# A change to a kernel

A Trainium2 kernel in raw Bass. Each change is traced through the code before it is run; then its result is given, and at the end why.

## The inputs

From the reference program:

~~~python
kernel_name = 'mk_adaln_d1_jaxref_r4_f00bca'
_drawn_inputs = setup_inputs
def setup_inputs(seed: int=0):
    np.random.seed(seed)
    _w = jnp.asarray
    def _L0_attn_setup():
        import jax, jax.numpy as jnp
        import numpy as np
        EPS = 1e-08
        def _combine(c1, c2):
            a1, b1 = c1
            a2, b2 = c2
            return (a1 * a2, a2 * b1 + b2)
        key = jax.random.key(seed)
        ks = jax.random.split(key, 5)
        B, S, D = (4, 512, 256)
        H = 2 * D
        x = jax.random.normal(ks[0], (B, S, D), dtype=jnp.float32)
        rms_scale = jnp.ones((D,), dtype=jnp.float32)
        split_scale = jax.random.uniform(ks[1], (D,), dtype=jnp.float32)
        W_K = jax.random.normal(ks[2], (D, H), dtype=jnp.float32) * D ** (-0.5)
        W_ugg = jax.random.normal(ks[3], (D, 3 * H), dtype=jnp.float32) * D ** (-0.5)
        W_out = jax.random.normal(ks[4], (H, D), dtype=jnp.float32) * H ** (-0.5)
        return {'x': x, 'rms_scale': rms_scale, 'split_scale': split_scale, 'W_K': W_K, 'W_ugg': W_ugg, 'W_out': W_out}
    _L0_attn_in = _L0_attn_setup()
    def _L0_ffn_setup():
        import jax, jax.numpy as jnp
        import numpy as np
        N_EMBED = 256
        FFN_HIDDEN = 1024
        NUM_EXPERTS = 8
        TOP_K = 2
        key = jax.random.key(seed)
        ks = jax.random.split(key, 8)
        d, f, E = (N_EMBED, FFN_HIDDEN, NUM_EXPERTS)
        s_d = 1.0 / np.sqrt(d)
        s_f = 1.0 / np.sqrt(f)
        return {'x': jax.random.normal(ks[0], (2, 512, d), dtype=jnp.float32), 'Wg': jax.random.uniform(ks[1], (d, E), jnp.float32, -s_d, s_d), 'bg': jax.random.uniform(ks[2], (E,), jnp.float32, -s_d, s_d), 'W1': jax.random.uniform(ks[3], (E, d, f), jnp.float32, -s_d, s_d), 'b1': jax.random.uniform(ks[4], (E, f), jnp.float32, -s_d, s_d), 'W2': jax.random.uniform(ks[5], (E, f, d), jnp.float32, -s_f, s_f), 'b2': jax.random.uniform(ks[6], (E, d), jnp.float32, -s_f, s_f)}
    _L0_ffn_in = _L0_ffn_setup()
    _L0_c = _w((lambda *s: np.random.randn(*s).astype(np.float32) * 0.05)(4, 256))
    _L0_wmod = _w((lambda *s: np.random.randn(*s).astype(np.float32) * 0.05)(256, 6 * 256) * 256 ** (-0.5))
    _d = {'L0_attn_x': _L0_attn_in['x'], 'L0_attn_rms_scale': _L0_attn_in['rms_scale'], 'L0_attn_split_scale': _L0_attn_in['split_scale'], 'L0_attn_W_K': _L0_attn_in['W_K'], 'L0_attn_W_ugg': _L0_attn_in['W_ugg'], 'L0_attn_W_out': _L0_attn_in['W_out'], 'L0_ffn_Wg': _L0_ffn_in['Wg'], 'L0_ffn_bg': _L0_ffn_in['bg'], 'L0_ffn_W1': _L0_ffn_in['W1'], 'L0_ffn_b1': _L0_ffn_in['b1'], 'L0_ffn_W2': _L0_ffn_in['W2'], 'L0_ffn_b2': _L0_ffn_in['b2'], 'L0_c': _L0_c, 'L0_wmod': _L0_wmod}
    _x0 = _d['L0_attn_x']
    _d['L0_attn_x'] = jax.random.normal(jax.random.fold_in(jax.random.key(seed), 1), (4, 1024, 256), dtype=_x0.dtype)
    del _x0
    return _d
def setup_inputs(seed=0):
    import zlib
    import numpy as np
    out = dict(_drawn_inputs(seed))
    spreads = {'L0_attn_rms_scale': (1.0, 0.6)}
    factors = {'L0_attn_split_scale': 4.433,
     'L0_attn_W_K': 8.0,
     'L0_ffn_bg': 8.0,
     'L0_ffn_b1': 25.42,
     'L0_ffn_b2': 8.0}
    for name, (base, spread) in spreads.items():
        noise = np.random.default_rng([zlib.crc32(name.encode()), seed]).standard_normal(out[name].shape)
        drawn = base * np.exp(spread * noise) if base else spread * noise
        out[name] = jnp.asarray(drawn.astype(out[name].dtype))
    for name, factor in factors.items():
        out[name] = (out[name] * factor).astype(out[name].dtype)
    return out
~~~

## The kernel

This version passes the check below. Parts that the changes do not touch are left out, as marked.

~~~python
from contextlib import ExitStack
import concourse.bass as bass
from concourse import mybir
F32 = mybir.dt.float32
F32R = mybir.dt.float32r
BF16 = mybir.dt.bfloat16
I32 = mybir.dt.int32
ALU = mybir.AluOpType
ACT = mybir.ActivationFunctionType
AX = mybir.AxisListType.X
D = 256
H = 512
E = 8
FF = 1024
NF = FF // 128
T = 512
TE = 256
MW = 8
DW = D + MW
NG = 8
NB = 4
# ... lines 22 to 27 stand in the diff
    "x_loaded0", "x_loaded1", "x_loaded2", "wk_loaded", "wugg_loaded", "wout_loaded", "wmod_loaded", "wmod2_loaded",
    "vec_loaded", "gate_loaded", "b2_loaded0", "b2_loaded1", "const_made", "iota_made", "vec_turned", "vec_copied", "c_sigmoid",
    "c_silu", "scale_made", "mod_made", "mod0_copied", "mod_copied", "mod_guarded", "mod_written", "mod_loaded0",
    "mod_loaded1", "mod_loaded2", "zero_made", "pads_zeroed", "w_high", "w_low", "wout_gated", "b1_copied",
    "x_stats", "x_scaled", "h_ready", "h_squared", "rms_ready", "xn_ready", "xn_turned", "xn_high", "xn_low",
# ... lines 33 to 39 stand in the diff
    "rows_turned", "rows_high", "rows_low", "layer1_done", "gelu_done", "hidden_low", "layer2_done", "y_taken",
    "y_ready", "y_sent0", "y_sent1", "dve_a", "dve_b", "dve_c", "act_own", "pool_own",
)
def build(nc, x, rms, split, W_K, W_ugg, W_out, Wg, bg, W1, b1, W2, b2, c, wmod, out):
    x_rows = x.rearrange("b s d -> (b s) d")
    out_rows = out.rearrange("b s d -> (b s) d")
    Xd = nc.dram_tensor("disp_x", (E * CAP + E * 256, DW), F32, kind="Internal").ap()
# ... lines 47 to 50 left out
    with ExitStack() as ctx:
        def sb(stack, name, shape, dt=F32):
            return stack.enter_context(nc.sbuf_tensor(name, shape, dt))
# ... lines 54 to 68 left out
        ioi = sb(ctx, "ioi", [128, 210], I32)
# ... lines 70 to 81 left out
        rt = sb(ctx, "rt", [128, 4, 4, E])
# ... lines 83 to 86 left out
        pos = sb(ctx, "pos", [128, 2, 4 * NG], I32)
# ... lines 88 to 92 left out
        prei = sb(ctx, "prei", [128, 2, E], I32)
# ... lines 94 to 100 stand in the diff
        kf = sb(ctx, "kf", [128, E])
        kf3 = sb(ctx, "kf3", [128, 4])
        nmint = sb(ctx, "nmint", [128, E], I32)
        tp = [ctx.enter_context(nc.psum_tensor(f"tp{i}", [128, 512], F32)) for i in range(2)]
        mm = [ctx.enter_context(nc.psum_tensor(f"mm{i}", [128, 512], F32)) for i in range(4)]
# ... lines 106 to 124 left out
        with ExitStack() as p2:
            SH = [None, None]
            SL = [None, None]
            for i in range(2):
                SH[i] = sb(p2, f"SH{i}", [128, 4096], F32R)
                SL[i] = sb(p2, f"SL{i}", [128, 4096], F32R)
            xin = sb(p2, "xin", [128, 2, DW])
            xm = sb(p2, "xm", [128, 2, MW])
            tokb = sb(p2, "tokb", [128, 2], I32)
            wsl = sb(p2, "wsl", [128, 3, 2, 2])
            wB = sb(p2, "wB", [128, 2])
            nom = sb(p2, "nom", [128, 2])
# ... lines 137 to 143 stand in the diff
            ytmp = sb(p2, "ytmp", [128, 2, D])
            tokn = sb(p2, "tokn", [128, 2], I32)
            b1T = sb(p2, "b1T", [128, E * NF])
# ... lines 147 to 162 left out
        S = {name: ctx.enter_context(nc.semaphore("s_" + name)) for name in SEMAPHORES}
        own = {"dve_a": 0, "dve_b": 0, "dve_c": 0, "act_own": 0, "pool_own": 0}
# ... lines 165 to 167 left out
        def bc(ap, j):
            return ap.unsqueeze(1).to_broadcast([128, j, ap.shape[-1]])
# ... lines 170 to 179 left out
        def weave(*chains):
            live = list(chains)
            while live:
                for chain in list(live):
                    if next(chain, "done") == "done":
                        live.remove(chain)
# ... lines 186 to 202 left out
        def split_low(e, n, q):
            r = slice(q * 512, (q + 1) * 512)
            e.wait_ge(S["split_high1" if q < 4 else "split_high2"], 4 * n + q % 4 + 1)
            e.tensor_tensor(SL[n % 2][:, r], wraw[n % 2][:, r], SH[n % 2][:, r].bitcast(F32), ALU.subtract)\
                .then_inc(S["split_low1" if q < 5 else "split_low2"], 1)
        def split_done(e, n):
            e.wait_ge(S["split_low1"], 5 * (n + 1))
# ... lines 210 to 215 left out
        def count_of(e, rs, n):
            k, half = (e.alloc_register(f"{name}{n}") for name in ("tiles", "half"))
# ... lines 218 to 222 left out
        def more_tiles(e, rs, n, tile):
            k, half = count_of(e, rs, n)
            with e.Fori(0, k):
                tile(False, 2)
            with e.If_ne(half, 0):
                tile(False, 1)
# ... lines 229 to 231 left out
        def counter(e, engine, names):
            rl = {k: e.alloc_register(f"{engine}_{k}") for k in names}
            for r in rl.values():
                e.reg_mov(r, 0)
            def due(name, by):
                e.reg_add(rl[name], rl[name], by)
                e.wait_ge(S[name], rl[name])
                if engine in ("pool", "sp"):
                    e.sem_inc(S["tick_" + engine], 1)
            return rl, due
# ... lines 242 to 245 left out
        def sp_program(e):
# ... lines 247 to 278 left out
            for n in range(E):
                e.dma_start(Xd[n * CAP:n * CAP + 128, :], zfill).then_inc(S["pads_zeroed"], 16)
# ... lines 281 to 295 left out
            e.wait_ge(S["sent0"], 16 * 8 * 4)
# ... lines 297 to 302 left out
            r_pos, r_at, r_last = (e.alloc_register("sp_" + k) for k in ("pos", "at", "last"))
            rl, due = counter(e, "sp", ("rows_turned", "meta_copied"))
            def load(rows_of):
                due("rows_turned", 2)
# ... lines 307 to 321 stand in the diff
            e.sem_inc(S["meta_copied"], 1)
            for n in range(E):
                if n == 1:
                    e.wait_ge(S["pads_done"], 1)
                if n:
                    e.reg_load(r_last, nmint[0:1, n:n + 1])
                e.reg_mov(r_pos, 0)
                def rows_of(j):
                    e.reg_alu(r_at, r_pos, r_last, ALU.min)
# ... lines 331 to 337 stand in the diff
                        e.wait_ge(S["x2_scaled_last"], 1)
# ... lines 339 to 342 left out
                        e.reg_load(r_last, nmint[0:1, n:n + 1])
                    if first and n + 2 < E:
                        split_done(e, n)
                        load_w1(n + 2)
# ... lines 347 to 355 stand in the diff
                    load_w2(n + 2)
            load(lambda j: Xd[0:128, :])
        def pool_program(e):
# ... lines 359 to 371 left out
            e.iota(ioi[:, 32:64].rearrange("p (j e) -> p j e", j=4), [[0, 4], [CAP, E]], base=0,
                   channel_multiplier=0).then_inc(S["iota_made"], 1)
            e.iota(ioi[:, 64:176].rearrange("p (e m) -> p e m", e=E), [[0, E], [TE, 14]], base=2 * TE,
                   channel_multiplier=0).then_inc(S["iota_made"], 1)
            e.iota(ioi[:, 176:178], [[128, 2]], base=-127, channel_multiplier=1).then_inc(S["iota_made"], 1)
            e.iota(ioi[:, 180:196].rearrange("p (j e) -> p j e", j=2), [[128, 2], [256, E]], base=E * CAP,
                   channel_multiplier=1).then_inc(S["iota_made"], 1)
            for i in range(E // 2):
                e.memset(p32[:, :, i], float(32 ** i)).then_inc(S["iota_made"], 1)
# ... lines 381 to 384 left out
            e.iota(prem[:, :, 4].bitcast(I32), [[128, 2]], base=0, channel_multiplier=1).then_inc(S["meta_made"], 1)
            e.iota(prem[:, :, 5].bitcast(I32), [[0, 2]], base=5, channel_multiplier=0).then_inc(S["meta_made"], 1)
# ... lines 387 to 429 left out
            def ln2_modulate(g):
# ... lines 431 to 434 left out
                if g + 1 < NG - 1:
# ... lines 436 to 446 stand in the diff
                                             in_=h2all[:, j, :], in_offset=None).then_inc(S[name], 16)
            for g in range(NG):
# ... lines 449 to 468 left out
                if g >= 2:
# ... lines 470 to 475 stand in the diff
            send(g, 1)
            rl, due = counter(e, "pool", ("y_ready", "meta_copied", "y_sent0", "y_sent1", "gb_loaded"))
            e.wait_ge(S["counts_ready"], 2)
            ks = counts_of(e)
            def gather():
                due("meta_copied", 1)
                for j in range(2):
                    e.indirect_dma_start(out=gbr[:, j, :], out_offset=None, in_=modd.rearrange("b (n d) -> (b n) d", d=D),
                                         in_offset=bass.IndirectOffsetOnAxis(ap=xm[:, j, 5:6].bitcast(I32), axis=0))\
                        .then_inc(S["gb_loaded"], 16)
            def add(j):
                e.indirect_dma_start(out=out_rows, out_offset=bass.IndirectOffsetOnAxis(ap=tokb[:, j:j + 1], axis=0),
                                     in_=ysb[:, j, :], in_offset=None, compute_op=ALU.add)\
                    .then_inc(S["y_sent1" if j else "y_sent0"], 16)
            e.wait_ge(S["x2_stored0"], 16 * (NG // 2))
            e.wait_ge(S["x2_stored1"], 16 * (NG // 2))
            e.reg_mov(rl["meta_copied"], 1)
            gather()
            e.wait_ge(S["pad_places"], 2)
            e.wait_ge(S["few_ready"], 1)
            r_few = e.alloc_register("pool_few")
            e.reg_load(r_few, few[0:1, 0:1])
# ... lines 498 to 501 left out
            e.sem_inc(S["pads_done"], 1)
# ... lines 503 to 508 stand in the diff
                    if not (first and n == 0):
                        due("y_sent0", 0)
                        due("y_sent1", 0)
                    add(0)
                    if parts == 2:
                        due("y_ready", 1)
                    gather()
                    if parts == 2:
                        due("y_sent0", 16)
                        add(1)
                        e.reg_add(rl["y_sent1"], rl["y_sent1"], 16)
                    else:
                        e.reg_add(rl["y_sent0"], rl["y_sent0"], 16)
                tiles(e, ks, n, tile)
            due("gb_loaded", 32)
# ... lines 524 to 529 stand in the diff
                e.wait_ge(S["scale_made"], 1)
                e.activation(WH[:, k, cols], wat[:, k, cols], ACT.Copy, scale=sv[:, k:k + 1]).then_inc(S["w_high"], 1)
            def mod_rows(n):
                e.wait_ge(S["mod_made"], n + 3)
                e.activation(modr[:, n * 512:(n + 1) * 512], mm[n][0:NB, :], ACT.Copy).then_inc(S["mod_copied"], 1)
            def ln1_scale(g):
                e.wait_ge(S["x_stats"], g + 1)
                past(e, "x2_ready", g - 3)
                for j in range(4):
                    i = e.activation(hb[:, g % 4, j, :], xb[:, g % 3, j, :], ACT.Identity,
                                     scale=rsn[:, g % 2, 0, j:j + 1], bias=rsn[:, g % 2, 1, j:j + 1])
# ... lines 541 to 559 left out
            def gates_in(g, hc):
# ... lines 561 to 565 left out
                e.activation(kb[:, hc, 1:T + 1], mm[0][:, :], ACT.Sigmoid).then_inc(S["k_ready"], 1)
                e.wait_ge(S["main_done"], 4 * n + 2)
                past(e, "u_gated", n - 1)
                e.activation(sgi[:, n % 2, :], mm[1][:, :], ACT.Sigmoid).then_inc(S["in_gated"], 1)
            def gate_out(g, hc):
                n = 4 * g + hc
                e.wait_ge(S["main_done"], 4 * n + 4)
                e.activation(mm[3][:, :], mm[3][:, :], ACT.Sigmoid).then_inc(S["out_gated"], 1)
# ... lines 574 to 581 left out
            def ln2_scale(g):
                e.wait_ge(S["x2_stats"], g + 1)
                e.wait_ge(S["pads_zeroed"], 16 * E)
                for j in range(4) if g < NG - 1 else range(2, 4):
                    scale, bias = (rsn2[:, g % 2, q, j:j + 1] for q in range(2))
# ... lines 587 to 650 left out
            gate_sigmoid(g - 1)
# ... lines 652 to 664 stand in the diff
            e.activation(b1T[:, :], vT[:, 0:64], ACT.Copy).then_inc(S["b1_copied"], 1)
            ks = []
            e.wait_ge(S["b1_copied"], 1)
            for n in range(E):
                def tile(first, parts):
# ... lines 670 to 680 stand in the diff
                    part()
                    if first and n == 0:
                        e.wait_ge(S["counts_ready"], 2)
# ... lines 684 to 689 stand in the diff
                e.wait_ge(S["w_low"], 4)
# ... lines 691 to 693 left out
                for q in range(2 * part, 2 * part + 2):
# ... lines 695 to 697 left out
                    for k in range(2):
                        for t, (a, b) in enumerate(((WH, xh), (WH, xl), (WL, xh))):
                            i = e.matmul(mm[q][:, :], a[:, k, c0:c0 + 128], b[:, g % 2, k, :],
# ... lines 701 to 705 left out
            def turn_xn(g):
# ... lines 707 to 709 left out
                past(e, "ranks_read", g - 2)
# ... lines 711 to 741 left out
            def logits(g):
                e.wait_ge(S["h2t_copied"], 2 * g + 2)
                e.wait_ge(S["gate_loaded"], 32)
                if g >= NG - 2:
                    e.wait_ge(S["k_ready"], 4 * NG)
                    e.wait_ge(S["chosen"], g)
# ... lines 748 to 753 left out
            def rank(g):
                e.wait_ge(S["chosen"], g + 1)
# ... lines 756 to 758 left out
                if g >= NG - 2:
                    e.wait_ge(S["in_gated"], 4 * NG)
                    e.wait_ge(S["ranks_read"], g)
# ... lines 762 to 766 left out
                e.matmul(o, ones[:, :], bc(csum[:, :], 4), start=False, stop=True,
                         skip_group_check=True).then_inc(S["ranked"], 1)
# ... lines 769 to 816 left out
            e.wait_ge(S["x2_ready"], NG)
# ... lines 818 to 831 stand in the diff
            for n in range(E):
                s = n % 2
                w1h, w1l = (t[s][:, 0:2048].rearrange("p (c n) -> p c n", c=2) for t in (SH, SL))
                w2h, w2l = (t[s][:, 2048:4096].rearrange("p (c n) -> p c n", c=NF) for t in (SH, SL))
                if n == 0:
                    e.wait_ge(S["split_low1"], 5)
                    e.wait_ge(S["ranks_read"], NG)
# ... lines 839 to 845 stand in the diff
                                         start=(k == 0 and t == 0), stop=(k == 1 and t == 2))
                    i.then_inc(S["layer1_done"], 1)
# ... lines 848 to 854 stand in the diff
                                         start=(f == 0 and j == 0 and t == 0), stop=(f == NF - 1 and t == 2),
                                         skip_group_check=True)
                    i.then_inc(S["layer2_done"], 1)
                def tile(first, parts):
                    due("rows_low", 2)
                    for f in range(NF):
                        layer1(f, parts)
                        if first and n == 0 and f == 4:
                            e.wait_ge(S["split_low2"], 3)
                        if f >= 4:
                            layer2(f - 4, parts)
                    layer2(NF - 4, parts)
                    if first and n == 0:
                        e.wait_ge(S["counts_ready"], 2)
                        ks.extend(counts_of(e))
                    turn()
                    for f in range(NF - 3, NF):
# ... lines 872 to 877 stand in the diff
                for _ in range(3):
# ... lines 879 to 906 left out
            def weights_low(part, k):
                cols = kinds_of(part)
                e.wait_ge(S["w_high"], 2 * part + k + 1)
                e.scalar_tensor_tensor(WL[:, k, cols], wat[:, k, cols], sv[:, k:k + 1], WH[:, k, cols].bitcast(F32),
                                       ALU.mult, ALU.subtract).then_inc(S["w_low"], 1)
            def mod_guards():
# ... lines 913 to 923 left out
                e.sem_inc(S["mod_guarded"], 1)
# ... lines 925 to 929 left out
            def recur(g, hc):
# ... lines 931 to 933 left out
                e.tensor_tensor(mm[2][:, :], mm[2][:, :], sgi[:, n % 2, :], ALU.mult).then_inc(S["u_gated"], 1)
# ... lines 935 to 944 left out
                e.tensor_tensor(og[:, n % 2, :], ob[:, :], mm[3][:, :], ALU.mult).then_inc(S["o_gated"], 1)
# ... lines 946 to 979 left out
            def top2(g):
# ... lines 981 to 985 left out
                def first(src, mx, to):
                    yield from lk(e, e.tensor_tensor(rt[:, 0, :, :], src, wide(mx), ALU.is_equal), "dve_b")
                    yield from lk(e, e.tensor_tensor(rt[:, 0, :, :], rt[:, 0, :, :], em8, ALU.mult), "dve_b")
                    yield from lk(e, e.tensor_reduce(rmin[:, :], rt[:, 0, :, :], AX, ALU.min), "dve_b")
# ... lines 990 to 992 left out
                yield from lk(e, e.tensor_reduce(m1, Lg[:, :, :], AX, ALU.max), "dve_b")
                yield from first(Lg[:, :, :], m1, sel1)
                yield from lk(e, e.scalar_tensor_tensor(rt[:, 1, :, :], sel1, -3e38, Lg[:, :, :], ALU.mult, ALU.add), "dve_b")
                yield from lk(e, e.tensor_reduce(m2, rt[:, 1, :, :], AX, ALU.max), "dve_b")
                yield from first(rt[:, 1, :, :], m2, sel2)
                e.tensor_tensor(selb[:, :, :], sel1, sel2, ALU.add).then_inc(S["chosen"], 1)
                yield
                past(e, "weights_ready", g)
                e.tensor_tensor(exw[:, :, 0:E], Lg[:, :, :], wide(m1), ALU.subtract)
                yield
                e.tensor_tensor(exw[:, :, E], m2, m1, ALU.subtract).then_inc(S["gate_diff"], 1)
            def gate_weights(g):
                hm = h2all[:, 4 * g:4 * g + 4, :]
                e.wait_ge(S["gate_sigmoid"], g + 1)
                yield from lk(e, e.tensor_scalar(exw[:, :, :], sgw[:, :, :], -1.0, 1.0, ALU.mult, ALU.add), "dve_c")
                yield from lk(e, e.reciprocal(exw[:, :, :], exw[:, :, :]), "dve_c")
                yield from lk(e, e.tensor_tensor(exw[:, :, :], sgw[:, :, :], exw[:, :, :], ALU.mult), "dve_c")
                yield from lk(e, e.tensor_reduce(wsum[:, 0, :], exw[:, :, 0:E], AX, ALU.add), "dve_c")
                yield from lk(e, e.scalar_tensor_tensor(wsum[:, 1, :], wsum[:, 0, :], 1e-8, exw[:, :, E],
                                                        ALU.mult, ALU.add), "dve_c")
                yield from lk(e, e.tensor_scalar(wsum[:, 1, :], wsum[:, 1, :], 1.0, None, ALU.add), "dve_c")
                yield from lk(e, e.reciprocal(hm[:, :, D], wsum[:, 1, :]), "dve_c")
                e.tensor_tensor(hm[:, :, D + 1], exw[:, :, E], hm[:, :, D], ALU.mult).then_inc(S["weights_ready"], 1)
            def place(g):
                e.wait_ge(S["ranked"], g + 1)
                sel1, sel2 = (sel[:, q, :, :] for q in range(2))
                e.tensor_tensor(rt[:, 2, :, :], at_places(g).rearrange("p (j e) -> p j e", j=4), ebase, ALU.add)\
                    .then_inc(S["ranks_read"], 1)
# ... lines 1021 to 1026 stand in the diff
                yield from lk(e, e.tensor_tensor(rt[:, 3, :, :], rt[:, 2, :, :], sel1, ALU.mult), "dve_b")
                hm = h2all[:, 4 * g:4 * g + 4, :]
                e.wait_ge(S["meta_made"], 7)
                yield from lk(e, e.tensor_reduce(hm[:, :, D + 2], rt[:, 3, :, :], AX, ALU.add), "dve_b")
                yield from lk(e, e.tensor_tensor(rt[:, 3, :, :], rt[:, 2, :, :], sel2, ALU.mult), "dve_b")
                yield from lk(e, e.tensor_reduce(hm[:, :, D + 3], rt[:, 3, :, :], AX, ALU.add), "dve_b")
                e.tensor_copy(pos[:, :, 4 * g:4 * g + 4], hm[:, :, D + 2:D + 4].rearrange("p j q -> p q j"))\
                    .then_inc(S["places_ready"], 1)
                if g == NG - 1:
                    return
                past(e, "counted", g)
                yield from lk(e, e.tensor_reduce(kf[:, :], selb[:, :, :].rearrange("p j e -> p e j"), AX, ALU.add), "dve_b")
                e.tensor_tensor(csum[:, :], csum[:, :], kf[:, :], ALU.add).then_inc(S["counted"], 1)
            def pads_go(n0, n1):
                t, x_, v = (prex[:, q, :, n0:n1] for q in range(1, 4))
                dmp = dump[:, :, n0:n1]
                link(e, e.tensor_tensor(t, x_, dmp, ALU.subtract), "dve_a")
                link(e, e.tensor_tensor(t, t, v, ALU.mult), "dve_a")
                link(e, e.tensor_tensor(t, t, dmp, ALU.add), "dve_a")
                e.tensor_scalar(prei[:, :, n0:n1], t, float(DW // MW), float(D // MW), ALU.mult, ALU.add)\
                    .then_inc(S["pad_places"], 1)
            def pads():
                x_, v = prex[:, 2, :, :], prex[:, 3, :, :]
                link(e, e.tensor_tensor(x_, rt[:, 2, 0:2, :], tq.unsqueeze(2).to_broadcast([128, 2, E]), ALU.subtract),
                     "dve_a")
                link(e, e.tensor_tensor(v, x_, ebase[:, 0:2, :], ALU.is_ge), "dve_a")
                link(e, e.scalar_tensor_tensor(v, selb[:, 0:2, :], 0.5, v, ALU.is_lt, ALU.mult), "dve_a")
                pads_go(0, 1)
            def pads_where():
                a, x_, v = (prex[:, q, :, :] for q in (0, 2, 3))
                link(e, e.tensor_tensor(a, ebase[:, 0:2, :], bc(nf[:, 0, :], 2), ALU.add), "dve_a")
                link(e, e.tensor_tensor(a, x_, a, ALU.is_ge), "dve_a")
                link(e, e.tensor_tensor(v, v, a, ALU.mult), "dve_a")
                pads_go(1, E)
            def counts():
                e.wait_ge(S["total_counted"], 1)
# ... lines 1063 to 1068 stand in the diff
                yield from lk(e, e.scalar_tensor_tensor(kf2[:, 0, :], kf2[:, 0, :], 2.0, kf2[:, 1, :], ALU.add, ALU.add), "dve_a")
                yield from lk(e, e.tensor_tensor(kf2[:, 0, :], kf2[:, 0, :], iof[:, 196:204], ALU.mult), "dve_a")
                yield from lk(e, e.tensor_reduce(kf3[:, 0:2], kf2[:, 0, :].rearrange("p (h i) -> p h i", h=2), AX, ALU.add), "dve_a")
                e.tensor_copy(kpk[:, :], kf3[:, 0:2]).then_inc(S["counts_ready"], 1)
                yield
                yield from lk(e, e.tensor_reduce(kf3[:, 2:3], nf[:, 1, :], AX, ALU.min), "dve_a")
                e.tensor_scalar(few[:, :], kf3[:, 2:3], 0.0, None, ALU.is_lt).then_inc(S["few_ready"], 1)
            weave(ln1_stats(0))
            e.wait_ge(S["mod_made"], 1)
            e.tensor_scalar(mb[:, 0, D:2 * D], mm[3][:, 0:D], 1.0, None, ALU.add).then_inc(S["mod0_copied"], 1)
# ... lines 1079 to 1086 left out
            weave(ln1_norm(0))
# ... lines 1088 to 1090 left out
            for g in range(NG):
                if g == 0:
                    mod_guards()
                    weave(ln1_stats(1))
                elif g + 2 < NG:
                    weave(ln1_stats(g + 2), ln1_norm(g + 1))
                elif g + 1 < NG:
                    weave(ln1_norm(g + 1))
# ... lines 1099 to 1101 left out
                if g >= 2:
                    weave(top2(g - 2))
                recur(g, 1)
                if g == 0:
                    weave(ln1_norm(1), ln1_stats(2))
                weave(*([ln2_stats(g - 1)] if g >= 1 else []), *([place(g - 2), gate_weights(g - 2)] if g >= 2 else []))
# ... lines 1108 to 1115 left out
            weave(ln2_stats(g), top2(g - 1))
# ... lines 1117 to 1127 left out
                e.tensor_tensor(hv, hv, bc(mod(g // 2, 3), 2), ALU.add).then_inc(S["h2_ready_last"], 1)
# ... lines 1129 to 1139 stand in the diff
            def part():
                for k in range(2):
                    due("rows_high", 1)
                    e.tensor_tensor(fl[:, k, :], tp[k][:, 0:TE], fh[:, k, :].bitcast(F32), ALU.subtract)\
                        .then_inc(S["rows_low"], 1)
# ... lines 1145 to 1158 stand in the diff
                def tile(first, parts):
# ... lines 1160 to 1171 stand in the diff
                        due("dve_c", 1)
# ... lines 1173 to 1182 stand in the diff
                            ks.extend(counts_of(e))
                        if first and n == 0 and f == NF - 1:
                            pads_where()
# ... lines 1186 to 1195 stand in the diff
                    columns()
                    due("layer2_done", NF)
                    e.tensor_tensor(ytmp[:, 0:parts, :], yb[0][:, 0:parts * D].rearrange("p (j d) -> p j d", j=parts),
                                    bc(b2b[:, n, :], parts), ALU.add).then_inc(S["y_taken"], 1)
                    due("y_taken", 1)
                    for j in range(parts):
                        sent = "y_sent1" if j else "y_sent0"
                        if not (first and n == 0):
                            due(sent, 16)
                        mark(e.tensor_copy(tokb[:, j:j + 1], tokn[:, j:j + 1]))
                        due("dve_c", 1)
                        e.scalar_tensor_tensor(ysb[:, j, :], ytmp[:, j, :], wB[:, j:j + 1], gbr[:, j, :],
                                               ALU.mult, ALU.mult).then_inc(S["y_ready"], 1)
                tile(True, 2)
                more_tiles(e, ks, n, tile)
        block = ctx.enter_context(nc.Block())
        @block.sync
        def _(e):
            sp_program(e)
# ... lines 1215 to 1242 left out
~~~

## The check

Each version is built for the chip and then run in the instruction-level simulator with its race detector on. The run must end, and the outputs must be finite and agree with the reference within bounds. A version can fail by a data race, a semaphore race, a deadlock, NaN or inf, wrong values, a read of memory that it has not written, or a refusal by the build. The simulator fills memory that was never written with NaN and refuses most reads of bytes that still belong to an earlier tile. The race detector takes semaphore waits and drains, with what follows from them, as order. Queue order serves between TensorE's matmuls and transposes, except in the row-tile case below; on another engine it does not order a compute instruction's write after an earlier compute instruction's read, whatever the distance. It also counts as data races, when nothing orders them, two engines on one PSUM bank and 32-partition quadrant, reads included; two matmuls from different row tiles of one tiling mode into one bank and quadrant; and two Pool instructions in which different Q7 cores both read or both write the same 16 partitions, the cores being counted from each operand's start partition. A wait on an engine's compute instruction covers its earlier compute instructions. Most reads of SBUF or PSUM bytes last written under another tensor's name are refused, padding included.

## Change 1, to the kernel above

~~~diff
--- before.py
+++ after.py
@@ -22,6 +22,8 @@
 TOK = NG * T
 CAP = TOK
 MAGIC = 0x5F3759DF
+SENT_6 = 16 * 8 * 2
+SENT_8 = 16 * 8 * 4
 KINDS = (("k_ready", 0), ("in_gated", 2), ("scanned", 1), ("o_gated", 3))
 X_LOADED = ("x_loaded0", "x_loaded1", "x_loaded2")
 SEMAPHORES = (
@@ -33,7 +35,7 @@
     "hx_ready", "main_done", "in_gated", "k_ready", "out_gated", "u_gated", "w_ready", "scanned",
     "o_gated", "projected", "x2_ready", "x2_stored0", "x2_stored1",
     "x2_summed", "x2_mean", "x2_squared", "x2_stats", "x2_scaled", "x2_scaled_last", "h2_ready", "h2_ready_last", "h2_turned", "h2t_copied", "logits_done",
-    "chosen", "ranked", "ranks_read", "places_ready", "sent0", "sent1", "sent2", "counted", "late_ready",
+    "chosen", "ranked", "ranks_read", "places_ready", "sent0", "sent1", "counted", "late_ready",
     "total_counted", "counts_ready", "gate_diff", "gate_sigmoid", "weights_ready", "pad_places", "pads_sent0",
     "pads_sent1", "few_ready", "pads_done", "meta_made", "meta_copied", "gb_loaded", "tick_pool", "tick_sp",
     "raw_loaded0", "raw_loaded1", "split_high1", "split_high2", "split_low1", "split_low2", "rows_loaded",
@@ -94,7 +96,7 @@
         nf = sb(ctx, "nf", [128, 2, E])
         few = sb(ctx, "few", [128, 1], I32)
         gl = sb(ctx, "gl", [128, 1])
-        lateint = sb(ctx, "lateint", [1, 1], I32)
+        lateint = sb(ctx, "lateint", [1, 2], I32)
         ncmp = sb(ctx, "ncmp", [128, 2, E, 14])
         kf2 = sb(ctx, "kf2", [128, 2, E])
         kpk = sb(ctx, "kpk", [128, 2], I32)
@@ -137,7 +139,6 @@
             gbr = sb(p2, "gbr", [128, 2, D])
             fh = sb(p2, "fh", [128, 2, TE], F32R)
             fl = sb(p2, "fl", [128, 2, TE], F32R)
-            h32 = sb(p2, "h32", [128, 2, TE])
             hh = sb(p2, "hh", [128, NF, TE], F32R)
             hl = sb(p2, "hl", [128, NF, TE], F32R)
             ysb = sb(p2, "ysb", [128, 2, D])
@@ -307,15 +308,18 @@
                 due("meta_copied", 1)
                 for j in range(2):
                     e.dma_start(xin[:, j, :], rows_of(j)).then_inc(S["rows_loaded"], 16)
-            r_late = e.alloc_register("sp_late")
+            r_late, r_soon, r_sooner, r_sent, r_due = (e.alloc_register("sp_" + k) for k in ("late", "soon", "sooner", "sent", "due"))
             e.wait_ge(S["late_ready"], 1)
             e.reg_load(r_late, lateint[0:1, 0:1])
+            e.reg_load(r_soon, lateint[0:1, 1:2])
+            e.reg_alu(r_soon, r_soon, 1, ALU.logical_shift_left)
+            e.reg_add(r_sooner, r_soon, 1)
             e.reg_mov(r_last, CAP - 128)
             e.wait_ge(S["sent0"], 16 * 8 * 4)
-            e.wait_ge(S["sent1"], 16 * 8 * 2)
+            e.wait_ge(S["sent1"], SENT_6)
             e.wait_ge(S["pads_sent0"], 32)
             with e.If_ne(r_late, 0):
-                e.wait_ge(S["sent2"], 16 * 8 * 2)
+                e.wait_ge(S["sent1"], SENT_8)
                 e.wait_ge(S["counts_ready"], 1)
                 e.reg_load(r_last, nmint[0:1, 0:1])
             e.sem_inc(S["rows_turned"], 2)
@@ -331,7 +335,20 @@
                     e.reg_add(r_at, r_at, n * CAP)
                     e.reg_add(r_pos, r_pos, 128)
                     return Xd[bass.ds(e.snap(r_at, min_val=0, max_val=E * CAP - 128), 128), :]
+                def wait_for_groups():
+                    e.reg_add(r_sent, r_pos, TE)
+                    e.reg_alu(r_sent, r_sent, 1, ALU.logical_shift_left)
+                    e.reg_alu(r_sent, r_sent, r_soon, ALU.max)
+                    e.reg_alu(r_sent, r_sent, r_sooner, ALU.min)
+                    e.reg_alu(r_sent, r_sent, 1, ALU.bitwise_and)
+                    e.reg_alu(r_sent, r_sent, 8, ALU.logical_shift_left)
+                    e.reg_add(r_sent, r_sent, SENT_6)
+                    e.reg_alu(r_due, r_sent, SENT_6, ALU.max)
+                    e.wait_ge(S["sent1"], r_due)
+                    e.sem_inc(S["tick_sp"], 1)
                 def tile(first, parts):
+                    if n == 0 and not first:
+                        wait_for_groups()
                     load(rows_of)
                     if first and n == 0:
                         e.wait_ge(S["x2_scaled"], NG)
@@ -347,9 +364,9 @@
                 if n == 0:
                     tile(True, 2)
                     ks = counts_of(e)
-                    e.wait_ge(S["sent2"], 16 * 8 * 2)
+                    more_tiles(e, ks, n, tile)
+                    e.wait_ge(S["sent1"], SENT_8)
                     load_b2(1, E)
-                    more_tiles(e, ks, n, tile)
                 else:
                     tiles(e, ks, n, tile)
                 if n + 2 < E:
@@ -436,11 +453,13 @@
                     beside(g + 1, 3)
                 e.tensor_tensor(hv, hv, bc(mod(b, 3), 4), ALU.add).then_inc(S["h2_ready"], 1)
             def send(g, half):
-                name = "sent0" if g < 4 else "sent1" if g < NG - 2 else "sent2"
+                name = "sent0" if g < 4 else "sent1"
                 e.wait_ge(S["places_ready"], g + 1)
                 e.wait_ge(S["weights_ready"], g + 1)
                 e.wait_ge(S["pads_sent0"], 32)
                 e.wait_ge(S["pads_zeroed"], 16 * E)
+                if g > 5:
+                    e.wait_ge(S[name], 16 * 4 * (2 * (g - 4) + half))
                 for j in range(4 * g + 2 * half, 4 * g + 2 * half + 2):
                     for p in (pos[:, 0, :], pos[:, 1, :]):
                         e.indirect_dma_start(out=Xd, out_offset=bass.IndirectOffsetOnAxis(ap=p[:, j:j + 1], axis=0),
@@ -470,6 +489,7 @@
                     send(g - 2, 0)
             g = NG - 1
             send(g - 2, 1)
+            e.wait_ge(S["sent1"], SENT_6)
             send(g - 1, 0)
             send(g - 1, 1)
             send(g, 0)
@@ -503,6 +523,7 @@
             for n in range(E):
                 def tile(first, parts):
                     if first and n + 1 < E:
+                        e.wait_ge(S["split_low1"], 5 * (n + 2))
                         for q in range(5, 8):
                             split_low(e, n + 1, q)
                     due("y_ready", 1)
@@ -524,6 +545,7 @@
             due("y_sent0", 0)
             due("y_sent1", 0)
         def act_program(e):
+            rl, due = counter(e, "act", ("layer1_done", "layer2_done", "rows_turned"))
             def weights_high(part, k):
                 cols = kinds_of(part)
                 e.wait_ge(S[("wk_loaded", "wugg_loaded")[part]], 16)
@@ -652,13 +674,11 @@
             ln2_scale(g)
             h2t_copy(g)
             gate_sigmoid(g)
-            rl, due = counter(e, "act", ("layer1_done", "hidden_low", "layer2_done", "rows_turned"))
             def part():
                 for k in range(2):
                     due("rows_turned", 1)
                     e.activation(fh[:, k, :], tp[k][:, 0:TE], ACT.Copy).then_inc(S["rows_high"], 1)
             e.reg_mov(rl["rows_turned"], 2)
-            e.sem_inc(S["gelu_done"], 4)
             part()
             e.activation(gl[:, :], zcol[:, :], ACT.Gelu_apprx_tanh)
             e.wait_ge(S["logits_done"], NG)
@@ -670,11 +690,10 @@
                     c_ = slice(0, 128 * parts)
                     for f in range(NF):
                         due("layer1_done", 1)
-                        due("hidden_low", 1)
                         due("layer2_done", 1)
                         bias = b1T[:, n * NF + f:n * NF + f + 1]
-                        e.activation(h32[:, f % 2, c_], mm[f % 4][:, c_], ACT.Gelu_apprx_tanh, bias=bias)
-                        e.activation(hh[:, f, c_], mm[f % 4][:, c_], ACT.Gelu_apprx_tanh, bias=bias)\
+                        e.activation(hh[:, f, c_], mm[f % 4][:, c_], ACT.Gelu_apprx_tanh, bias=bias)
+                        e.activation(mm[f % 4][:, c_], mm[f % 4][:, c_], ACT.Gelu_apprx_tanh, bias=bias)\
                             .then_inc(S["gelu_done"], 1)
                         if first and n + 1 < E and f >= 4:
                             split_high(e, n + 1, f)
@@ -684,6 +703,7 @@
                         ks.extend(counts_of(e))
                 tiles(e, ks, n, tile)
         def pe_program(e):
+            rl, due = counter(e, "pe", ("hidden_low", "y_taken", "rows_loaded", "rows_low"))
             def main_part(g, hc, part):
                 n = 4 * g + hc
                 e.wait_ge(S["xn_low"], 2 * g + 2)
@@ -818,14 +838,12 @@
             for j in range(4):
                 e.matmul(yb[1][:, 0:E], ones[:, :], selb[:, j, :], start=(j == 0), stop=False)
             e.matmul(yb[1][:, 0:E], ones[:, :], csum[:, :], start=False, stop=True).then_inc(S["total_counted"], 1)
-            rl, due = counter(e, "pe", ("gelu_done", "hidden_low", "y_taken", "rows_loaded", "rows_low"))
             def turn():
                 due("rows_loaded", 32)
                 for k in range(2):
                     for j in range(2):
                         i = e.transpose(tp[k][:, j * 128:(j + 1) * 128], xin[:, j, k * 128:(k + 1) * 128], ident[:, :])
                     i.then_inc(S["rows_turned"], 1)
-            e.reg_mov(rl["hidden_low"], 2)
             e.sem_inc(S["layer2_done"], NF)
             turn()
             ks = []
@@ -839,7 +857,8 @@
                 else:
                     split_done(e, n)
                 def layer1(f, parts):
-                    due("gelu_done", 1)
+                    if f >= 4:
+                        due("hidden_low", 1)
                     for k in range(2):
                         for t, (a, b) in enumerate(((w1h, fh), (w1h, fl), (w1l, fh))):
                             i = e.matmul(mm[f % 4][:, 0:TE], a[:, k, f * 128:(f + 1) * 128], b[:, k, :],
@@ -848,7 +867,8 @@
                 def layer2(f, parts):
                     if f == 0:
                         due("y_taken", 1)
-                    due("hidden_low", 1)
+                    if f >= 4:
+                        due("hidden_low", 1)
                     for j in range(parts):
                         for t, (a, b) in enumerate(((hh, w2h), (hh, w2l), (hl, w2h))):
                             i = e.matmul(yb[0][:, j * D:(j + 1) * D], a[:, f, j * 128:(j + 1) * 128], b[:, f, :],
@@ -872,6 +892,7 @@
                         layer2(f, parts)
                 tiles(e, ks, n, tile)
         def dve_program(e):
+            rl, due = counter(e, "dve", ("gelu_done", "rows_high", "layer2_done", "y_taken", "y_sent0", "y_sent1", "rows_loaded", "gb_loaded", "dve_c"))
             def rsqrt(v, y, a):
                 yield from lk(e, e.tensor_scalar(a.bitcast(I32), v.bitcast(I32), 1, None, ALU.logical_shift_right), "dve_a")
                 yield from lk(e, e.tensor_scalar(y.bitcast(I32), a.bitcast(I32), -1, MAGIC, ALU.mult, ALU.add), "dve_a")
@@ -1021,6 +1042,7 @@
                 yield
                 e.wait_ge(S["ranks_read"], g + 1)
                 if g == NG - 2:
+                    e.tensor_copy(lateint[0:1, 1:2], rt[0:1, 2, 0, 0:1])
                     e.tensor_scalar(lateint[0:1, 0:1], rt[0:1, 2, 0, 0:1], float(TE), None, ALU.is_lt)\
                         .then_inc(S["late_ready"], 1)
                     yield
@@ -1063,6 +1085,7 @@
                 yield from lk(e, e.tensor_copy(nf[:, 0, :], yb[1][:, 0:E]), "dve_a")
                 yield from lk(e, e.tensor_scalar(nf[:, 1, :], nf[:, 0, :], -128.0, None, ALU.add), "dve_a")
                 e.tensor_scalar(nmint[:, :], nf[:, 1, :], 0.0, None, ALU.max).then_inc(S["counts_ready"], 1)
+            def tile_counts():
                 yield from lk(e, e.tensor_tensor(ncmp[:, :, :, :], nf[:, :, :].unsqueeze(3).to_broadcast([128, 2, E, 14]),
                                                  thr.unsqueeze(1).to_broadcast([128, 2, E, 14]), ALU.is_gt), "dve_a")
                 yield from lk(e, e.tensor_reduce(kf2[:, :, :], ncmp[:, :, :, :], AX, ALU.add), "dve_a")
@@ -1129,11 +1152,11 @@
             weave(place(g - 1), gate_weights(g - 1))
             for q in range(5):
                 split_low(e, 0, q)
+            e.reg_mov(rl["layer2_done"], NF)
+            e.reg_mov(rl["y_taken"], 1)
+            e.sem_inc(S["y_taken"], 1)
             weave(top2(g))
             weave(place(g), gate_weights(g), counts())
-            rl, due = counter(e, "dve", ("gelu_done", "rows_high", "layer2_done", "y_taken", "y_sent0", "y_sent1", "rows_loaded", "gb_loaded", "dve_c"))
-            e.reg_mov(rl["gelu_done"], 4)
-            e.reg_mov(rl["layer2_done"], NF)
             e.reg_mov(rl["dve_c"], own["dve_c"])
             def mark(ins):
                 ins.then_inc(S["dve_c"], 1)
@@ -1145,14 +1168,12 @@
             def columns():
                 due("rows_loaded", 32)
                 e.tensor_copy(xm[:, :, :], xin[:, :, D:DW]).then_inc(S["meta_copied"], 1)
-            e.sem_inc(S["hidden_low"], 2)
-            e.sem_inc(S["y_taken"], 1)
-            e.reg_mov(rl["y_taken"], 1)
             ks = []
             part()
             columns()
             for q in range(5, 8):
                 split_low(e, 0, q)
+            weave(tile_counts())
             for n in range(E):
                 if n < 2:
                     e.wait_ge(S["b2_loaded1" if n else "b2_loaded0"], 16)
@@ -1160,12 +1181,12 @@
                     a, b, c_ = (wsl[:, q, :, :] for q in range(3))
                     at = xm[:, :, 2:4]
                     small = {
-                        1: lambda: e.tensor_tensor(a, at, nom[:, :].unsqueeze(2).to_broadcast([128, 2, 2]), ALU.is_ge),
-                        2: lambda: e.scalar_tensor_tensor(b, at, float((n + 1) * CAP), a, ALU.is_lt, ALU.mult),
-                        3: lambda: e.tensor_tensor(c_, b, xm[:, :, 0:2], ALU.mult),
-                        4: lambda: e.tensor_reduce(wB[:, :], c_, AX, ALU.add),
-                        5: lambda: e.tensor_scalar(nom[:, :], nom[:, :], float(TE), None, ALU.add),
-                        6: lambda: e.tensor_copy(tokn[:, :], xm[:, :, 4].bitcast(I32)),
+                        0: lambda: e.tensor_tensor(a, at, nom[:, :].unsqueeze(2).to_broadcast([128, 2, 2]), ALU.is_ge),
+                        1: lambda: e.scalar_tensor_tensor(b, at, float((n + 1) * CAP), a, ALU.is_lt, ALU.mult),
+                        2: lambda: e.tensor_tensor(c_, b, xm[:, :, 0:2], ALU.mult),
+                        3: lambda: e.tensor_reduce(wB[:, :], c_, AX, ALU.add),
+                        4: lambda: e.tensor_scalar(nom[:, :], nom[:, :], float(TE), None, ALU.add),
+                        5: lambda: e.tensor_copy(tokn[:, :], xm[:, :, 4].bitcast(I32)),
                     }
                     if first:
                         mark(e.tensor_scalar(nom[:, :], nom0, float(n * CAP), None, ALU.add))
@@ -1173,10 +1194,10 @@
                     for f in range(NF):
                         due("gelu_done", 1)
                         w_ = slice(0, 128 * parts)
-                        e.tensor_tensor(hl[:, f, w_], h32[:, f % 2, w_], hh[:, f, w_].bitcast(F32), ALU.subtract)\
+                        e.tensor_tensor(hl[:, f, w_], mm[f % 4][:, w_], hh[:, f, w_].bitcast(F32), ALU.subtract)\
                             .then_inc(S["hidden_low"], 1)
                         if f in small:
-                            if f > 1:
+                            if f > 0:
                                 due("dve_c", 1)
                             mark(small[f]())
                         if first and n == 0 and f == 4:
@@ -1186,10 +1207,8 @@
                         if first and n + 1 < E:
                             if f < 4:
                                 split_high(e, n + 1, f)
-                            if f in (2, 3, 5, 6):
-                                split_low(e, n + 1, (2, 3, 5, 6).index(f))
-                    if first and n + 1 < E:
-                        split_low(e, n + 1, 4)
+                            if f in range(1, 6):
+                                split_low(e, n + 1, f - 1)
                     due("dve_c", 1)
                     part()
                     due("gb_loaded", 32)
~~~

### Trace

**Step 1. Hunks in order.**
- Constants `SENT_6` = 256 and `SENT_8` = 512.
- `sent2` goes; groups 4 to 7 all count on `sent1`.
- `lateint` grows to two I32.
- `h32` [128, 2, TE] goes.
- SP: new registers, and the late wait goes to `sent1` ≥ 512.
- SP: `wait_for_groups` before each later expert-0 tile. The full send wait and `load_b2(1, E)` move behind `more_tiles`.
- Pool: `send` waits between halves for g > 5, and there is a 256 wait before `send(g - 1, 0)`. A new `split_low1` wait precedes the Pool's `split_low`.
- ACT: counter moved up; `hidden_low` and the initial `gelu_done` 4 dropped. GELU goes to `hh`, then in place over `mm[f % 4]`.
- PE: counter moved up, `gelu_done` wait dropped, `hidden_low` waits for f ≥ 4 in both layers, initial 2 dropped.
- DVE: counter moved; `lateint[0:1, 1:2]` written; `counts` split into `counts` and `tile_counts`; `small` shifted by one f; `hl` reads `mm[f % 4]`; `split_low` at f = 1 to 5.

**Step 2. Send counts.** Can one wait on `sent1` be met by different increments? A half is 2 j × 2 places × 16 = 64, a group 128. Groups 4 and 5 total 256. Group 6 half 0 waits 16·4·(2·2+0) = 256, half 1 waits 320, group 7 waits 384 and 448. No group-6 increment can exist below 256, so `e.wait_ge(S["sent1"], SENT_6)` means all of groups 4 and 5; 512 is the full total. Closed by `if g > 5`.

**Step 3. SP arithmetic.** Take soon = 600, so `r_soon` = 1200 and `r_sooner` = 1201.
- Tile at `r_pos` = 256: (256+256)·2 = 1024, max 1200, min 1201 gives 1200, bit 0, result 256.
- Tile at 512: 768·2 = 1536, clamped to 1201, bit 1, shifted to 256, result 512.
- Equality (pos+256 = 600) gives 1200, bit 0, and rows 344..599 lie below 600.

The clamp `r_last` is at least soon−128 and does not move such a tile. The rank formula itself is left out; the existing late test uses the same value. After the last expert-0 tile, `e.wait_ge(S["sent1"], SENT_8)` stands before any expert-1 load. `r_late` and `r_soon` are read after `late_ready`, raised by the DVE instruction after the copy, so both words are written.

**Step 4. `tile_counts` and deadlock.** Who needs `counts_ready` 2 before DVE reaches it? DVE must first pass `part()` (ACT `rows_high`), `columns()` (`rows_loaded`) and three `split_low`. SP's first load needs at most `counts_ready` ≥ 1, raised in `counts()`. ACT and PE wait for 2 only late in the first tile; the Pool waits for 2 before its `gather`, which `columns()` does not need. No cycle shows in the printed lines; the unprinted ones around SP's `counts_of` cannot be checked.

**Step 5. `hidden_low` on the PE.** First trip: layer1(0..3) take no due. layer1(4) waits 1, so hl[0] has been formed from mm[0]; layer2(0) then needs that same 1. layer1(5), (6), (7) wait 2, 3, 4; layer2(4) to layer2(7) wait 5, 6, 7, 8. DVE raises 8 per tile. The next tile's layer1(0) overwrites mm[0] after 8, so hl[4] has finished with it. The PE write against the DVE read is closed by `due("hidden_low", 1)`.

**Step 6. `hh` reuse.** ACT dropped its `hidden_low` wait. Can it overwrite `hh[f]` while DVE still reads the old one? `layer1_done` of the next tile comes after the PE's wait for 8, so DVE's reads are covered; layer 2's reads are covered by `layer2_done`. `gelu_done` now starts at 0 on both sides, which is consistent.

**Step 7. The two activations on one PSUM bank.** ACT now issues, with nothing between them:

`e.activation(hh[:, f, c_], mm[f % 4][:, c_], ACT.Gelu_apprx_tanh, bias=bias)`
`e.activation(mm[f % 4][:, c_], mm[f % 4][:, c_], ...).then_inc(S["gelu_done"], 1)`

At f = 0, parts = 2, the first reads mm[0] columns 0..255 on 128 partitions; the second writes those same bytes. Is the write ordered after the first's read? The three `due` calls became two, both before the first activation, and the first carries no increment. The only increment is on the second.

The Trainium skill calls the ScalarE queue strict FIFO, but that is issue order, and the check states that queue order outside TensorE does not order a write after an earlier read, whatever the distance. Could another wait cover it? None lies between the two instructions, and there is no drain. In the former code both activations only read mm[f % 4], writing `h32` and `hh`, so this pair did not exist.

The surrounding code guards the same pattern on DVE: `past(e, "counted", g)` precedes the rewrite of `kf`, which the preceding `csum` add read. The pair stands unordered at f = 0 of the first tile and at every later f and tile.

**Step 8. The same write against other engines.** PE finished the bank (`layer1_done`), and DVE reads after `gelu_done`. An fp32 ScalarE write to PSUM is legal, and using one bank as input and output of a single activation already occurs with `mm[3]`. Only the same-engine pair remains open.

**Step 9. Remaining places.** `small[0]` at f = 0 reads `nom` written by a marked instruction; the `due("dve_c", 1)` under `if first` closes it. Six marks meet five dues at f = 1..5 and one after the loop. The Pool's `split_low1` wait for 5·(n+2) is met by DVE at f = 1..5, and those steps need nothing from the Pool behind this wait; q = 4 needs ACT's `split_high` at f = 4, which comes before DVE's f = 5. `load_b2` is later than before, and DVE waits on `b2_loaded1` at n = 1.

**Step 10. Weighing.** The counts, the SP arithmetic and the DVE/PE handshake close. The ACT pair in step 7 does not depend on the schedule: it is unordered at the first f of the first expert tile. The in-place values would be numerically right if executed in order, so the expected first failure is the race report on `mm[0]`, not wrong values.

Verdict before the run: it fails with a data race (chance of passing: 7 in 100).

### Result

The version passed the check. It also gave the right result on a Trainium2 chip.

## Why change 1 passed

A near version failed with a data race:

~~~text
RaceCondition: Single-core race (core 0)
READ(xm) without proper synchronization with prior op WRITE(xm) which is DVE instruction #932, but this READ is only synchronized with DVE instructions through #931.
Prior Instruction I-11132 : DVE TensorCopy wait:S[s_rows_loaded]>=R[DVE_dve_rows_loaded] out=[dt.float32@xm_set:[[16, 128], [1, 16]]] in=[dt.float32@xin_set+256:[[528, 128], [264, 2], [1, 8]]]  update:S[s_meta_copied]++1
Current Instruction I-11150 : DVE TensorTensor out=[dt.float32@wsl_set:[[12, 128], [1, 4]]] in=[dt.float32@xm_set+2:[[16, 128], [8, 2], [1, 2]], dt.float32@nom_set:[[2, 128], [1, 2], [0, 2]]] op=AluOpType.is_ge  update:S[s_dve_c]++1
~~~

From that version to this one (the hunks that bear on the fault; 6 others are left out):

~~~diff
--- before.py
+++ after.py
@@ -1166,12 +1169,4 @@
                 due("rows_loaded", 32)
                 e.tensor_copy(xm[:, :, :], xin[:, :, D:DW]).then_inc(S["meta_copied"], 1)
-            def weigh(j):
-                if j == 0:
-                    due("y_taken", 1)
-                due("y_sent1" if j else "y_sent0", 16)
-                mark(e.tensor_copy(tokb[:, j:j + 1], tokn[:, j:j + 1]))
-                due("dve_c", 1)
-                e.scalar_tensor_tensor(ysb[:, j, :], ytmp[:, j, :], wB[:, j:j + 1], gbr[:, j, :], ALU.mult, ALU.mult)\
-                    .then_inc(S["y_ready"], 1)
             ks = []
             part()
@@ -1202,6 +1197,4 @@
                         e.tensor_tensor(hl[:, f, w_], mm[f % 4][:, w_], hh[:, f, w_].bitcast(F32), ALU.subtract)\
                             .then_inc(S["hidden_low"], 1)
-                        if f in (1, 2) and not (first and n == 0):
-                            weigh(f - 1)
                         if f in small:
                             if f > 0:
@@ -1224,8 +1217,15 @@
                     e.tensor_tensor(ytmp[:, 0:parts, :], yb[0][:, 0:parts * D].rearrange("p (j d) -> p j d", j=parts),
                                     bc(b2b[:, n, :], parts), ALU.add).then_inc(S["y_taken"], 1)
+                    due("y_taken", 1)
+                    for j in range(parts):
+                        sent = "y_sent1" if j else "y_sent0"
+                        if not (first and n == 0):
+                            due(sent, 16)
+                        mark(e.tensor_copy(tokb[:, j:j + 1], tokn[:, j:j + 1]))
+                        due("dve_c", 1)
+                        e.scalar_tensor_tensor(ysb[:, j, :], ytmp[:, j, :], wB[:, j:j + 1], gbr[:, j, :],
+                                               ALU.mult, ALU.mult).then_inc(S["y_ready"], 1)
                 tile(True, 2)
                 more_tiles(e, ks, n, tile)
-            weigh(0)
-            weigh(1)
         block = ctx.enter_context(nc.Block())
         @block.sync
~~~

The place where the near version broke is the row metadata. This change re-keys the `is_ge` on `at = xm[:, :, 2:4]` from f = 1 to f = 0, so in a later tile of an expert it is among the first DVE instructions after the previous tile's `columns()` wrote `xm`. The order comes from the tail. After `columns()`, the `ytmp` add raises `y_taken` and DVE executes `due("y_taken", 1)`. By the stated check, a wait on an engine's compute instruction covers its earlier compute instructions, so the `xm` copy is covered. First tiles also have the `nom` mark followed by `due("dve_c", 1)`.

The near version had put that `due` in `weigh(0)`, called at f = 1, after the f = 0 read. Its message names exactly this pair: TensorCopy I-11132 writes `xm`, and TensorTensor I-11150 reads it, synchronised only through DVE #931 while the write is #932. This version drops `weigh` and waits directly after the add.

The other exposed place is ACT reading `mm[f % 4]` twice and then writing it in place, with no printed wait between the two activations. The run reported no race there. The Trainium skill calls ScalarE strict FIFO, and the second activation reads each element before replacing it. That makes in-order results on the chip plausible, but the check's text does not take queue order outside TensorE as ordering a write after an earlier read, so why the detector accepted the pair is not shown.

The trace in hindsight. Step 7 carried the wrong forecast. It found `e.activation(mm[f % 4][:, c_], mm[f % 4][:, c_], ...)` after a read of the same bank, and applied the stated rule on write after read as certain. It did not weigh that the writer reads those same elements itself. Printed code shows no wait there, so the step was right about the lines and wrong that the run must report them. The passing version contains the pair. Step 10 repeated the same forecast.

Step 9 stopped short: it closed `small[0]` for `nom` only and never asked who last wrote `xm`. Following `columns()` to the next tile's f = 0 would have shown the dependence on the tail's waits, `due("y_taken", 1)` and the `due("dve_c", 1)` after each `tokb` copy, the lines whose move broke the near version.

Step 3's equality example is loose. `r_pos` moves by 128 per `rows_of` call and each tile's `load` makes two, so `pos` = 344 cannot occur; soon = 512 with `pos` = 256, rows 256 to 511, gives bit 0 and the same conclusion. Steps 2 and 5 recount correctly.

To carry over. When a small DVE step moves earlier in a tile loop, list every operand it reads that DVE wrote and find, across the loop's back edge, the wait on a DVE compute instruction issued at or after that operand's last write, or an explicit drain. An in-place ScalarE rewrite just after a ScalarE read of the same bytes was not reported here, so it did not merit near certainty of a race.
